# Destination of the weight-magnitude pass in a raw Bass gated cross-attention and ternary-FFN kernel

A Trainium2 kernel in raw Bass, reviewed for correctness before it was run.

## The reference

~~~python
import numpy as np
import jax
import jax.numpy as jnp
def _softmax(x, axis=-1):
    return jax.nn.softmax(x, axis=axis)
def _gelu(x):
    return jax.nn.gelu(x, approximate=True)
def _silu(x):
    return jax.nn.silu(x)
def _sigmoid(x):
    return jax.nn.sigmoid(x)
def _layernorm(x, axis=-1, eps=1e-05):
    m = jnp.mean(x, axis=axis, keepdims=True)
    v = jnp.var(x, axis=axis, keepdims=True)
    return (x - m) / jnp.sqrt(v + eps)
def _scatter_add(tgt, idx, src, axis=0):
    return tgt.at[idx].add(src)
def _segment_sum(src, seg, n):
    return jax.ops.segment_sum(src, seg, n)
kernel_name = 'mk_flamingo_gated_d1_seqx_r4_6d3a7f'
def setup_inputs(seed: int=0):
    np.random.seed(seed)
    _w = jnp.asarray
    def _rec_inputs():
        import jax
        import jax.numpy as jnp
        _rk = jax.random.key(seed)
        x = -0.0002928 + 1 * jax.random.normal(jax.random.fold_in(_rk, 1), (16, 128, 256), jnp.float32)
        _lenS = 128 - jax.random.randint(jax.random.fold_in(_rk, 7), (16,), 0, max(1, 128 // 4) + 1, jnp.int32)
        _lenS2 = 128 - jax.random.randint(jax.random.fold_in(_rk, 8), (16,), 0, max(1, 128 // 4) + 1, jnp.int32)
        _ctx_1024P = jax.random.normal(jax.random.fold_in(_rk, 11), (16, 16, 256), jnp.float32)
        _ctx_1024c = jax.random.dirichlet(jax.random.fold_in(_rk, 511), 0.3 * jnp.ones((16,), jnp.float32), (16, 128))
        _ctx_1024t = jnp.einsum('bsk,bkd->bsd', _ctx_1024c, _ctx_1024P)
        _ctx_1024t = _ctx_1024t * jax.lax.rsqrt(jnp.mean(jnp.square(_ctx_1024t)) + 1e-12) * 0.953939
        ctx_1024 = -1.39393e-06 + 0.999914 * (_ctx_1024t + 0.3 * jax.random.normal(jax.random.fold_in(_rk, 611), (16, 128, 256), jnp.float32))
        _g = jax.random.normal(jax.random.fold_in(_rk, 9001), (2, 1), jnp.float32)
        _g = jnp.sign(_g) * jnp.maximum(jnp.abs(_g), 1.0) + (_g == 0) * 1.0
        g_xattn = _g[0]
        g_ffn = _g[1]
        return (x, ctx_1024, g_xattn, g_ffn)
    x, ctx_1024, g_xattn, g_ffn = _rec_inputs()
    def _L0_xattn_setup():
        import jax, jax.numpy as jnp
        import numpy as np
        N_HEADS = 16
        D_MODEL = 256
        D_K = D_MODEL // N_HEADS
        key = jax.random.key(seed)
        ks = jax.random.split(key, 7)
        B, S = (2, 512)
        scale = 1.0 / np.sqrt(D_MODEL)
        return {'q': jax.random.normal(ks[0], (B, S, D_MODEL), dtype=jnp.float32), 'k': jax.random.normal(ks[1], (B, S, D_MODEL), dtype=jnp.float32), 'v': jax.random.normal(ks[2], (B, S, D_MODEL), dtype=jnp.float32), 'Wq': jax.random.normal(ks[3], (D_MODEL, D_MODEL), dtype=jnp.float32) * scale, 'Wk': jax.random.normal(ks[4], (D_MODEL, D_MODEL), dtype=jnp.float32) * scale, 'Wv': jax.random.normal(ks[5], (D_MODEL, D_MODEL), dtype=jnp.float32) * scale, 'Wo': jax.random.normal(ks[6], (D_MODEL, D_MODEL), dtype=jnp.float32) * scale}
    _L0_xattn_all = _L0_xattn_setup()
    _L0_xattn_in = {k: v for k, v in _L0_xattn_all.items() if k in ('Wq', 'Wk', 'Wv', 'Wo')}
    del _L0_xattn_all
    def _L0_ffn_setup():
        import jax, jax.numpy as jnp
        import numpy as np
        B, S, D_MODEL, D_HIDDEN = (4, 512, 256, 1024)
        def act_quant(x):
            scale = 127.0 / jnp.clip(jnp.max(jnp.abs(x), axis=-1, keepdims=True), 1e-05)
            return jnp.clip(jnp.round(x * scale), -128, 127) / scale
        def weight_quant(w):
            scale = 1.0 / jnp.clip(jnp.mean(jnp.abs(w)), 1e-05)
            return jnp.clip(jnp.round(w * scale), -1, 1) / scale
        def bit_linear(x, w):
            xq = x + jax.lax.stop_gradient(act_quant(x) - x)
            wq = w + jax.lax.stop_gradient(weight_quant(w) - w)
            return jnp.einsum('bsd,hd->bsh', xq, wq)
        def depthwise_conv1d(x_bcl, w, b):
            y = jax.lax.conv_general_dilated(x_bcl, w, window_strides=(1,), padding=[(1, 1)], dimension_numbers=('NCH', 'OIH', 'NCH'), feature_group_count=x_bcl.shape[1])
            return y + b[None, :, None]
        key = jax.random.key(seed)
        ks = jax.random.split(key, 5)
        lim1 = 1.0 / np.sqrt(D_MODEL)
        lim2 = 1.0 / np.sqrt(D_HIDDEN)
        limc = 1.0 / np.sqrt(3.0)
        return {'x': jax.random.normal(ks[0], (B, S, D_MODEL), dtype=jnp.float32), 'w1': jax.random.uniform(ks[1], (D_HIDDEN, D_MODEL), jnp.float32, -lim1, lim1), 'conv_w': jax.random.uniform(ks[2], (D_HIDDEN, 1, 3), jnp.float32, -limc, limc), 'conv_b': jax.random.uniform(ks[3], (D_HIDDEN,), jnp.float32, -limc, limc), 'w2': jax.random.uniform(ks[4], (D_MODEL, D_HIDDEN), jnp.float32, -lim2, lim2)}
    _L0_ffn_all = _L0_ffn_setup()
    _L0_ffn_in = {k: v for k, v in _L0_ffn_all.items() if k in ('w1', 'conv_w', 'conv_b', 'w2')}
    del _L0_ffn_all
    return {'x': x, 'ctx_1024': ctx_1024, 'g_xattn': g_xattn, 'g_ffn': g_ffn, 'L0_xattn_Wq': _L0_xattn_in['Wq'], 'L0_xattn_Wk': _L0_xattn_in['Wk'], 'L0_xattn_Wv': _L0_xattn_in['Wv'], 'L0_xattn_Wo': _L0_xattn_in['Wo'], 'L0_ffn_w1': _L0_ffn_in['w1'], 'L0_ffn_conv_w': _L0_ffn_in['conv_w'], 'L0_ffn_conv_b': _L0_ffn_in['conv_b'], 'L0_ffn_w2': _L0_ffn_in['w2']}
def reference(x, ctx_1024, g_xattn, g_ffn, L0_xattn_Wq, L0_xattn_Wk, L0_xattn_Wv, L0_xattn_Wo, L0_ffn_w1, L0_ffn_conv_w, L0_ffn_conv_b, L0_ffn_w2):
    import jax
    import jax.numpy as jnp
    def _L0_xattn_ref(q, k, v, Wq, Wk, Wv, Wo):
        import jax, jax.numpy as jnp
        import numpy as np
        N_HEADS = 16
        D_MODEL = 256
        D_K = D_MODEL // N_HEADS
        B, S, _ = q.shape
        def split_heads(x):
            return x.reshape(B, S, N_HEADS, D_K).transpose(0, 2, 1, 3)
        query = split_heads(q @ Wq.T)
        key_ = split_heads(k @ Wk.T)
        value = split_heads(v @ Wv.T)
        scores = jnp.einsum('bhqd,bhkd->bhqk', query, key_) / jnp.sqrt(jnp.asarray(D_K, dtype=query.dtype))
        attn_probs = jax.nn.softmax(scores, axis=-1)
        attn_out = jnp.einsum('bhqk,bhkd->bhqd', attn_probs, value)
        x = attn_out.transpose(0, 2, 1, 3).reshape(B, S, D_MODEL)
        return x @ Wo.T
    def _L0_ffn_ref(x, w1, conv_w, conv_b, w2):
        import jax, jax.numpy as jnp
        import numpy as np
        B, S, D_MODEL, D_HIDDEN = (4, 512, 256, 1024)
        def act_quant(x):
            scale = 127.0 / jnp.clip(jnp.max(jnp.abs(x), axis=-1, keepdims=True), 1e-05)
            return jnp.clip(jnp.round(x * scale), -128, 127) / scale
        def weight_quant(w):
            scale = 1.0 / jnp.clip(jnp.mean(jnp.abs(w)), 1e-05)
            return jnp.clip(jnp.round(w * scale), -1, 1) / scale
        def bit_linear(x, w):
            xq = x + jax.lax.stop_gradient(act_quant(x) - x)
            wq = w + jax.lax.stop_gradient(weight_quant(w) - w)
            return jnp.einsum('bsd,hd->bsh', xq, wq)
        def depthwise_conv1d(x_bcl, w, b):
            y = jax.lax.conv_general_dilated(x_bcl, w, window_strides=(1,), padding=[(1, 1)], dimension_numbers=('NCH', 'OIH', 'NCH'), feature_group_count=x_bcl.shape[1])
            return y + b[None, :, None]
        h = bit_linear(x, w1)
        h = depthwise_conv1d(h.transpose(0, 2, 1), conv_w, conv_b)
        h = h.transpose(0, 2, 1)
        h = jax.nn.silu(h)
        return bit_linear(h, w2)
    x = x + jnp.tanh(g_xattn[0]) * _L0_xattn_ref(_layernorm(x, axis=-1), ctx_1024, ctx_1024, L0_xattn_Wq, L0_xattn_Wk, L0_xattn_Wv, L0_xattn_Wo)
    x = x + jnp.tanh(g_ffn[0]) * _L0_ffn_ref(_layernorm(x, axis=-1), L0_ffn_w1, L0_ffn_conv_w, L0_ffn_conv_b, L0_ffn_w2)
    return x
_drawn_inputs = setup_inputs
def setup_inputs(seed=0):
    import zlib
    import numpy as np
    out = dict(_drawn_inputs(seed))
    spreads = {}
    factors = {}
    for name, (base, spread) in spreads.items():
        noise = np.random.default_rng([zlib.crc32(name.encode()), seed]).standard_normal(out[name].shape)
        drawn = base * np.exp(spread * noise) if base else spread * noise
        out[name] = jnp.asarray(drawn.astype(out[name].dtype))
    for name, factor in factors.items():
        out[name] = (out[name] * factor).astype(out[name].dtype)
    return out
~~~

## The kernel before

This version failed with a data race:

~~~text
RaceCondition: Single-core race (core 0)
WRITE(absw) without proper synchronization with prior op WRITE(absw) which is Activation instruction #8, but this WRITE is only synchronized with Activation instructions through #5.
Prior Instruction I-1590 : ACT Activation wait:S[w1_in]>=16 out=[dt.float32@absw_set:[[2048, 128], [1, 2048]], dt.float32@abs_sum_set:[[2, 128], [1, 1]]] in=[dt.float32@w1f_set:[[2048, 128], [1, 2048]], 0, 1, 0] func=ActivationFunctionType.Abs 
Current Instruction I-1592 : ACT Activation wait:S[w2_in]>=16 out=[dt.float32@absw_set:[[2048, 128], [1, 2048]], dt.float32@abs_sum_set+1:[[2, 128], [1, 1]]] in=[dt.float32@w2f_set:[[2048, 128], [1, 2048]], 0, 1, 0] func=ActivationFunctionType.Abs  update:S[abs_done]++1
~~~

~~~python
from contextlib import ExitStack
import concourse.bass as bass
from concourse import mybir
F32 = mybir.dt.float32
F32R = mybir.dt.float32r
BF16 = mybir.dt.bfloat16
ALU = mybir.AluOpType
ACT = mybir.ActivationFunctionType
AX = mybir.AxisListType
P = 128
NB = 16
D = 256
KD = D // P
NH = 16
DH = D // NH
HID = 1024
NC_ = HID // P
NG = 4
GH = NH // NG
ROW = P // NG
VW = DH + 1
PARTS = 3
SB = 4
GT = SB * P
NGRP = NB // SB
EPS_LN = 1e-5
EPS_Q = 1e-5
QMAX = 127.0
ROUND = 12582912.0
def wait(eng, sem, value):
    if isinstance(value, int) and value <= 0:
        return
    eng.wait_ge(sem, value)
def apart(eng, passed):
    eng.sem_inc(passed, 1)
def build(nc, x, ctxT, wqT, wkT, wvT, woT, w1T, w2T, cwb, gates, out):
    with ExitStack() as stack:
        def sb(name, shape, dt=F32):
            return stack.enter_context(nc.sbuf_tensor(name, shape, dt))
        def ps(name, cols):
            return stack.enter_context(nc.psum_tensor(name, [P, cols], F32))
        def sem(name):
            return stack.enter_context(nc.semaphore(name))
        ident = sb("ident", [P, P])
        ident16 = sb("ident16", [P, P], BF16)
        ones = sb("ones", [P, P])
        head_mask = sb("head_mask", [P, 2])
        pick = sb("pick", [P, GH])
        pick_w = sb("pick_w", [P, GH * P], BF16)
        minus_half = sb("minus_half", [P, 1])
        minus_round = sb("minus_round", [P, 1])
        plus_round = sb("plus_round", [P, 1])
        wq = sb("wq", [P, KD * D])
        wk = sb("wk", [P, KD * D])
        wv = sb("wv", [P, KD * D])
        wo = sb("wo", [P, KD * D])
        w1f = sb("w1f", [P, KD * HID])
        w2f = sb("w2f", [P, NC_ * D])
        w1q = sb("w1q", [P, KD * HID], BF16)
        w2q = sb("w2q", [P, NC_ * D], BF16)
        conv = sb("conv", [P, 4 * NC_])
        gate_row = sb("gate_row", [1, 2])
        gate = sb("gate", [P, 2])
        absw = sb("absw", [P, KD * HID])
        abs_sum = sb("abs_sum", [P, 2])
        w_mean = sb("w_mean", [P, 2])
        w_scale = sb("w_scale", [P, 2])
        w_deq = sb("w_deq", [P, 2])
        xin = [sb(f"xin{i}", [P, D]) for i in range(2)]
        cin = [sb(f"cin{i}", [P, KD * P]) for i in range(2)]
        xres = sb("xres", [P, NB * D])
        stats1 = sb("stats1", [P, 6])
        mv1 = sb("mv1", [P, 2])
        var1 = sb("var1", [P, 1])
        rstd1 = sb("rstd1", [P, 1])
        xn = [sb(f"xn{i}", [P, D]) for i in range(2)]
        xnT = sb("xnT", [P, KD * P])
        QT = [sb(f"QT{i}", [P, KD * P]) for i in range(2)]
        KT = [sb(f"KT{i}", [P, KD * 2 * P]) for i in range(2)]
        QTr = sb("QTr", [P, KD * P], F32R)
        KTr = sb("KTr", [P, KD * 2 * P], F32R)
        V = [sb(f"V{i}", [P, NH * VW]) for i in range(2)]
        smax = sb("smax", [P, NH])
        negmax = sb("negmax", [P, P], BF16)
        maxT = [sb(f"maxT{i}", [P, P], BF16) for i in range(2)]
        prob = [sb(f"prob{g}", [P, GH * P]) for g in range(NG)]
        rden = sb("rden", [P, NH])
        att = sb("att", [P, D])
        attT = sb("attT", [P, KD * P])
        stats2 = sb("stats2", [P, 6])
        mv2 = sb("mv2", [P, 2])
        var2 = sb("var2", [P, 1])
        rstd2 = sb("rstd2", [P, 1])
        xn2 = sb("xn2", [P, D])
        qa = sb("qa", [P, 4])
        xdq = sb("xdq", [P, D])
        xrest = sb("xrest", [P, D])
        xpart = sb("xpart", [P, PARTS * D], BF16)
        xqT = sb("xqT", [P, PARTS * KD * NB * P], BF16)
        y = [sb(f"y{i}", [P, GT]) for i in range(2)]
        z = [sb(f"z{i}", [P, NC_ * GT]) for i in range(2)]
        zmax = sb("zmax", [P, 4])
        zdeq = [sb(f"zdeq{i}", [P, 1]) for i in range(2)]
        zq = sb("zq", [P, HID])
        zqT = [sb(f"zqT{i}", [P, HID], BF16) for i in range(2)]
        ps_max = [ps(f"ps_max{i}", 512) for i in range(2)]
        ps_score = ps("ps_score", 1024)
        ps_proj = ps("ps_proj", 1024)
        ps_av = ps("ps_av", 512)
        ps_out = ps("ps_out", 512)
        ps_k, ps_v = ps_proj[:, 0:256], ps_proj[:, 256:512]
        ps_xT, ps_q = ps_proj[:, 512:768], ps_proj[:, 768:1024]
        ps_maxT = ps_proj[:, 512:576].bitcast(BF16)
        ps_aT, ps_o = ps_out[:, 0:256], ps_out[:, 256:512]
        ps_xqT = ps_out[:, 0:PARTS * KD * P // 2].bitcast(BF16)
        ps_setup = ps_av[:, 0:4]
        ps_z, ps_zq = ps_score, ps_proj
        ps_f = [ps_av[:, 0:D], ps_out[:, 0:D]]
        ident_zero, ident_done, ident16_done, const_done = (
            sem("ident_zero"), sem("ident_done"), sem("ident16_done"), sem("const_done"))
        pick_done, pick_w_done, negmax_zero, v_ones = (
            sem("pick_done"), sem("pick_w_done"), sem("negmax_zero"), sem("v_ones"))
        x_in = [sem(f"x_in{i}") for i in range(2)]
        c_in = [sem(f"c_in{i}") for i in range(2)]
        wk_in, wv_in, wq_in, wo_in = sem("wk_in"), sem("wv_in"), sem("wq_in"), sem("wo_in")
        small_in, gate_in, xres_in, w1_in, w2_in = (
            sem("small_in"), sem("gate_in"), sem("xres_in"), sem("w1_in"), sem("w2_in"))
        abs_done, sums_ready, gate_ready, gate_done = (
            sem("abs_done"), sem("sums_ready"), sem("gate_ready"), sem("gate_done"))
        mean_done, scale_done, deq_done, wq1_step, wq2_step = (
            sem("mean_done"), sem("scale_done"), sem("deq_done"), sem("wq1_step"), sem("wq2_step"))
        st1_done, mv1_done, var1_done, rstd1_done, xn_done = (
            sem("st1_done"), sem("mv1_done"), sem("var1_done"), sem("rstd1_done"), sem("xn_done"))
        xT_ready, xT_done, kv_ready, k_done, v_done, q_ready, q_done = (
            sem("xT_ready"), sem("xT_done"), sem("kv_ready"), sem("k_done"), sem("v_done"), sem("q_ready"), sem("q_done"))
        kr_done, qr_done, max_ready, max_done, neg_hi, neg_done, mT_ready, mT_done = (
            sem("kr_done"), sem("qr_done"), sem("max_ready"), sem("max_done"), sem("neg_hi"),
            sem("neg_done"), sem("mT_ready"), sem("mT_done"))
        score_ready, exp_done, av_ready, rden_done, att_done, aT_ready, aT_done, o_ready = (
            sem("score_ready"), sem("exp_done"), sem("av_ready"), sem("rden_done"), sem("att_done"),
            sem("aT_ready"), sem("aT_done"), sem("o_ready"))
        x1_done, st2_done, mv2_done, var2_done, rstd2_done, xn2_done, qa_step, round_done, xdq_done = (
            sem("x1_done"), sem("st2_done"), sem("mv2_done"), sem("var2_done"), sem("rstd2_done"),
            sem("xn2_done"), sem("qa_step"), sem("round_done"), sem("xdq_done"))
        hi_done, rest_step, parts_done, xq_ready, xq_done = (
            sem("hi_done"), sem("rest_step"), sem("parts_done"), sem("xq_ready"), sem("xq_done"))
        h_ready, tap1_done, tap0_done, conv_done, z_done = (
            sem("h_ready"), sem("tap1_done"), sem("tap0_done"), sem("conv_done"), sem("z_done"))
        zT_ready, zmax_step, zs_done, zdeq_done, zq_done, zqT_ready, zqT_done, f_ready, res_done = (
            sem("zT_ready"), sem("zmax_step"), sem("zs_done"), sem("zdeq_done"), sem("zq_done"),
            sem("zqT_ready"), sem("zqT_done"), sem("f_ready"), sem("res_done"))
        gp_passed, dve_passed = sem("gp_passed"), sem("dve_passed")
        stored, const_ones, mask_done, rest_mid = (
            sem("stored"), sem("const_ones"), sem("mask_done"), sem("rest_mid"))
        block = stack.enter_context(nc.Block())
        def loads(b, p):
            return 8 * (b - p) + 16
        @block.sync
        def _(sp):
            def load_x(b, p):
                wait(sp, xn_done, b - 1)
                sp.dma_start(xin[p][:, :], x[bass.ds(b * P, P), :]).then_inc(x_in[p], 16)
            def load_c(b, p):
                wait(sp, kv_ready, b - 1)
                sp.dma_start(cin[p][:, :], ctxT[bass.ds(b * P, P), :]).then_inc(c_in[p], 16)
            load_x(0, 0)
            load_c(0, 0)
            tiled = "(k p) n -> p k n"
            sp.dma_start(wk[:, :].rearrange("p (k n) -> p k n", k=KD), wkT.rearrange(tiled, p=P)).then_inc(wk_in, 16)
            sp.dma_start(wv[:, :].rearrange("p (k n) -> p k n", k=KD), wvT.rearrange(tiled, p=P)).then_inc(wv_in, 16)
            sp.dma_start(wq[:, :].rearrange("p (k n) -> p k n", k=KD), wqT.rearrange(tiled, p=P)).then_inc(wq_in, 16)
            load_x(1, 1)
            load_c(1, 1)
            sp.dma_start(conv[:, :], cwb).then_inc(small_in, 16)
            sp.dma_start(gate_row[:, :], gates).then_inc(gate_in, 16)
            sp.dma_start(wo[:, :].rearrange("p (k n) -> p k n", k=KD), woT.rearrange(tiled, p=P)).then_inc(wo_in, 16)
            sp.dma_start(xres[:, :].rearrange("p (b n) -> p b n", b=NB),
                         x.rearrange("(b p) n -> p b n", p=P)).then_inc(xres_in, 16)
            sp.dma_start(w1f[:, :].rearrange("p (k n) -> p k n", k=KD), w1T.rearrange(tiled, p=P)).then_inc(w1_in, 16)
            sp.dma_start(w2f[:, :].rearrange("p (k n) -> p k n", k=NC_), w2T.rearrange(tiled, p=P)).then_inc(w2_in, 16)
            with sp.Fori(2, NB - 1, 2) as i:
                for p in range(2):
                    load_x(i + p, p)
                    load_c(i + p, p)
            with sp.Fori(0, NB) as v:
                sp.wait_ge(res_done, v + 1)
                sp.dma_start(out[bass.ds(v * P, P), :], xres[:, bass.ds(v * D, D)]).then_inc(stored, 16)
            sp.wait_ge(stored, 16 * NB)
        @block.gpsimd
        def _(gp):
            gp.memset(ident[:, :], 0.0).then_inc(ident_zero, 1)
            gp.memset(minus_half[:, :], -0.5).then_inc(const_done, 1)
            gp.memset(minus_round[:, :], -ROUND).then_inc(const_done, 1)
            gp.memset(plus_round[:, :], ROUND).then_inc(const_done, 1)
            gp.wait_ge(ident_zero, 1)
            gp.affine_select(out=ident[:, :], in_=ident[:, :], compare_op=ALU.not_equal, fill=1.0, base=0,
                             pattern=[[-1, P]], channel_multiplier=1).then_inc(ident_done, 1)
            gp.wait_ge(const_done, 1)
            def inv_std(b, mv, var, rstd, mv_done, var_done, rstd_done):
                gp.wait_ge(mv_done, b + 1)
                apart(gp, gp_passed)
                gp.tensor_scalar(var[:, :], mv[:, 1:2], EPS_LN, None, ALU.add).then_inc(var_done, 1)
                gp.wait_ge(var_done, b + 1)
                gp.tensor_tensor(rstd[:, :], var[:, :], minus_half[:, :], ALU.pow).then_inc(rstd_done, 1)
            def inv_std1(b):
                inv_std(b, mv1, var1, rstd1, mv1_done, var1_done, rstd1_done)
            def inv_std2(b):
                inv_std(b, mv2, var2, rstd2, mv2_done, var2_done, rstd2_done)
            def round_qk(b, p):
                gp.wait_ge(k_done, b + 1)
                wait(gp, max_ready, NG * b)
                apart(gp, gp_passed)
                gp.tensor_copy(KTr[:, :], KT[p][:, :]).then_inc(kr_done, 1)
                gp.wait_ge(q_done, b + 1)
                apart(gp, gp_passed)
                gp.tensor_copy(QTr[:, :], QT[p][:, :]).then_inc(qr_done, 1)
            def split(b):
                hi, mid, lo = (xpart[:, i * D:(i + 1) * D] for i in range(PARTS))
                gp.wait_ge(hi_done, b + 1)
                gp.tensor_tensor(xrest[:, :], xdq[:, :], hi, ALU.subtract).then_inc(rest_step, 1)
                gp.wait_ge(rest_step, b + 1)
                apart(gp, gp_passed)
                gp.tensor_copy(mid, xrest[:, :]).then_inc(rest_mid, 1)
                gp.wait_ge(rest_mid, b + 1)
                gp.tensor_tensor(lo, xrest[:, :], mid, ALU.subtract).then_inc(parts_done, 1)
            def step(b, p, a=True, ln=True, c=True):
                if c:
                    inv_std2(b - 1)
                if ln:
                    inv_std1(b + 2)
                if a:
                    round_qk(b + 1, 1 - p)
                if c:
                    split(b - 1)
            inv_std1(0)
            inv_std1(1)
            round_qk(0, 0)
            step(0, 0, c=False)
            step(1, 1)
            with gp.Fori(2, NB - 3, 2) as i:
                step(i, 0)
                step(i + 1, 1)
            step(NB - 2, 0, ln=False)
            def ternary(wf, wt, i, step_done):
                gp.wait_ge(scale_done, 1)
                gp.tensor_scalar(wf[:, :], wf[:, :], w_scale[:, i:i + 1], 1.0, ALU.mult, ALU.min).then_inc(step_done, 1)
                gp.wait_ge(step_done, 1)
                gp.tensor_scalar(wf[:, :], wf[:, :], -1.0, ROUND, ALU.max, ALU.add).then_inc(step_done, 1)
                gp.wait_ge(step_done, 2)
                gp.tensor_scalar(wt[:, :], wf[:, :], ROUND, None, ALU.subtract).then_inc(step_done, 1)
            ternary(w1f, w1q, 0, wq1_step)
            step(NB - 1, 1, a=False, ln=False)
            inv_std2(NB - 1)
            split(NB - 1)
            ternary(w2f, w2q, 1, wq2_step)
        @block.tensor
        def _(pe):
            def x_transpose(b, p):
                pe.wait_ge(xn_done, b + 1)
                wait(pe, mT_done, b)
                for t in range(KD):
                    mm = pe.transpose(ps_xT[:, t * P:(t + 1) * P], xn[p][:, t * P:(t + 1) * P], ident[:, :])
                mm.then_inc(xT_ready, 1)
            def project_kv(b, p):
                pe.wait_ge(c_in[p], loads(b, p))
                wait(pe, v_done, b)
                for t in range(KD):
                    for k in range(KD):
                        mm = pe.matmul(ps_k[:, t * P:(t + 1) * P], wk[:, k * D + t * P:k * D + (t + 1) * P],
                                       cin[p][:, k * P:(k + 1) * P], start=(k == 0), stop=(k == KD - 1))
                for k in range(KD):
                    mm = pe.matmul(ps_v, cin[p][:, k * P:(k + 1) * P], wv[:, k * D:(k + 1) * D],
                                   start=(k == 0), stop=(k == KD - 1))
                mm.then_inc(kv_ready, 1)
            def project_q(b):
                pe.wait_ge(xT_done, b + 1)
                for t in range(KD):
                    for k in range(KD):
                        mm = pe.matmul(ps_q[:, t * P:(t + 1) * P], wq[:, k * D + t * P:k * D + (t + 1) * P],
                                       xnT[:, k * P:(k + 1) * P], start=(k == 0), stop=(k == KD - 1))
                mm.then_inc(q_ready, 1)
            def row_scores(b, g):
                pe.wait_ge(kr_done, b + 1)
                pe.wait_ge(qr_done, b + 1)
                wait(pe, max_done, NG * b + g - 1)
                rows = slice(g * ROW, (g + 1) * ROW)
                for t in range(KD):
                    mm = pe.matmul(ps_max[g % 2][:, t * 2 * P:(t + 1) * 2 * P], QTr[rows, t * P:(t + 1) * P],
                                   KTr[rows, t * 2 * P:(t + 1) * 2 * P], start=True, stop=True)
                mm.then_inc(max_ready, 1)
            def max_transpose(b):
                pe.wait_ge(neg_done, b + 1)
                pe.wait_ge(q_done, b + 1)
                pe.transpose(ps_maxT, negmax[:, :], ident16[:, :]).then_inc(mT_ready, 1)
            def scores(b, p, g):
                pe.wait_ge(k_done, b + 1)
                pe.wait_ge(q_done, b + 1)
                pe.wait_ge(mT_done, b + 1)
                wait(pe, exp_done, NG * b + g - 1)
                rows = slice(g * ROW, (g + 1) * ROW)
                for j in range(GH):
                    t = j // 2
                    o = ps_score[:, (g % 2) * 512 + j * P:(g % 2) * 512 + (j + 1) * P]
                    pe.matmul(o, KT[p][rows, j * P:(j + 1) * P], QT[p][rows, t * P:(t + 1) * P],
                              start=True, stop=False)
                    mm = pe.matmul(o, pick_w[rows, j * P:(j + 1) * P], maxT[p][rows, :], start=False, stop=True)
                mm.then_inc(score_ready, 1)
            def weigh(b, p, g):
                pe.wait_ge(exp_done, NG * b + g + 1)
                if g == 0:
                    pe.wait_ge(v_done, b + 1)
                    wait(pe, att_done, b)
                for j in range(GH):
                    h = 8 * (j // 2) + 2 * g + j % 2
                    mm = pe.matmul(ps_av[:, h * VW:(h + 1) * VW], prob[g][:, j * P:(j + 1) * P],
                                   V[p][:, h * VW:(h + 1) * VW], start=True, stop=True)
                mm.then_inc(av_ready, 1)
            def att_transpose(b):
                pe.wait_ge(att_done, b + 1)
                wait(pe, xq_done, b)
                for t in range(KD):
                    mm = pe.transpose(ps_aT[:, t * P:(t + 1) * P], att[:, t * P:(t + 1) * P], ident[:, :])
                mm.then_inc(aT_ready, 1)
            def project_out(b):
                pe.wait_ge(aT_done, b + 1)
                for t in range(KD):
                    mm = pe.matmul(ps_o, attT[:, t * P:(t + 1) * P], wo[:, t * D:(t + 1) * D],
                                   start=(t == 0), stop=(t == KD - 1))
                mm.then_inc(o_ready, 1)
            def part_transpose(b):
                pe.wait_ge(parts_done, b + 1)
                for i in range(PARTS * KD):
                    mm = pe.transpose(ps_xqT[:, i * P:(i + 1) * P], xpart[:, i * P:(i + 1) * P], ident16[:, :])
                mm.then_inc(xq_ready, 1)
            def step(b, p, a=True, c=True):
                n, np_ = b + 1, 1 - p
                if a:
                    x_transpose(n, np_)
                    project_kv(n, np_)
                scores(b, p, 0)
                if a:
                    project_q(n)
                scores(b, p, 1)
                weigh(b, p, 0)
                if a:
                    row_scores(n, 0)
                scores(b, p, 2)
                weigh(b, p, 1)
                if a:
                    row_scores(n, 1)
                scores(b, p, 3)
                if c:
                    part_transpose(b - 1)
                weigh(b, p, 2)
                if a:
                    row_scores(n, 2)
                weigh(b, p, 3)
                if a:
                    row_scores(n, 3)
                att_transpose(b)
                if a:
                    max_transpose(n)
                project_out(b)
            pe.wait_ge(ident_done, 1)
            x_transpose(0, 0)
            pe.wait_ge(wk_in, 16)
            pe.wait_ge(wv_in, 16)
            project_kv(0, 0)
            pe.wait_ge(wq_in, 16)
            project_q(0)
            for g in range(NG):
                row_scores(0, g)
            pe.wait_ge(gate_in, 16)
            pe.wait_ge(const_ones, 1)
            pe.matmul(ps_setup[:, 0:2], ones[0:1, :], gate_row[:, :], start=True, stop=True).then_inc(gate_ready, 1)
            pe.wait_ge(ident16_done, 1)
            max_transpose(0)
            pe.wait_ge(pick_w_done, 1)
            pe.wait_ge(v_ones, 2)
            pe.wait_ge(wo_in, 16)
            pe.wait_ge(abs_done, 1)
            pe.wait_ge(gate_done, 1)
            pe.matmul(ps_setup[:, 2:4], ones[:, :], abs_sum[:, :], start=True, stop=True).then_inc(sums_ready, 1)
            pe.wait_ge(mean_done, 1)
            step(0, 0, c=False)
            step(1, 1)
            with pe.Fori(2, NB - 3, 2) as i:
                step(i, 0)
                step(i + 1, 1)
            step(NB - 2, 0)
            step(NB - 1, 1, a=False)
            part_transpose(NB - 1)
            def hidden(G, c):
                u = NC_ * G + c
                pe.wait_ge(conv_done, u + 1)
                for i in range(PARTS):
                    for k in range(KD):
                        mm = pe.matmul(ps_max[c % 2][:, :], w1q[:, k * HID + c * P:k * HID + (c + 1) * P],
                                       xqT[:, bass.ds((i * KD + k) * NB * P + G * GT, GT)],
                                       start=(i == 0 and k == 0), stop=(i == PARTS - 1 and k == KD - 1))
                mm.then_inc(h_ready, 1)
            def z_transpose(G, q, j):
                if j == 0:
                    pe.wait_ge(z_done, NC_ * G + NC_)
                for c in range(NC_):
                    mm = pe.transpose(ps_z[:, c * P:(c + 1) * P], z[q][:, c * GT + j * P:c * GT + (j + 1) * P],
                                      ident[:, :])
                mm.then_inc(zT_ready, 1)
            def zq_transpose(G, j):
                pe.wait_ge(zq_done, SB * G + j + 1)
                for c in range(NC_):
                    mm = pe.transpose(ps_zq[:, c * P:(c + 1) * P], zq[:, c * P:(c + 1) * P], ident[:, :])
                mm.then_inc(zqT_ready, 1)
            def project_down(G, j):
                pe.wait_ge(zqT_done, SB * G + j + 1)
                for c in range(NC_):
                    mm = pe.matmul(ps_f[j % 2], zqT[j % 2][:, c * P:(c + 1) * P], w2q[:, c * D:(c + 1) * D],
                                   start=(c == 0), stop=(c == NC_ - 1))
                mm.then_inc(f_ready, 1)
            def tokens(G, q, H=None):
                for j in range(SB):
                    z_transpose(G, q, j)
                    if H is not None:
                        hidden(H, 2 * j)
                        hidden(H, 2 * j + 1)
                    if j > 0:
                        project_down(G, j - 1)
                    zq_transpose(G, j)
                project_down(G, SB - 1)
            pe.wait_ge(xq_done, NB)
            pe.wait_ge(wq1_step, 3)
            pe.wait_ge(wq2_step, 3)
            with pe.Fori(0, NGRP - 1, 2) as G:
                for c in range(NC_):
                    hidden(G, c)
                tokens(G, 0, G + 1)
                tokens(G + 1, 1)
        @block.scalar
        def _(act):
            def x_copy(b):
                act.wait_ge(xT_ready, b + 1)
                act.activation(xnT[:, :], ps_xT, ACT.Copy).then_inc(xT_done, 1)
            def kv_copy(b, p):
                act.wait_ge(kv_ready, b + 1)
                wait(act, score_ready, NG * (b - 1))
                wait(act, kr_done, b - 1)
                for e in range(2):
                    ac = act.activation(KT[p][:, :].rearrange("p (t e k) -> p t e k", t=KD, e=2)[:, :, e, :],
                                        ps_k.rearrange("p (t k) -> p t k", t=KD), ACT.Copy,
                                        scale=head_mask[:, e:e + 1])
                ac.then_inc(k_done, 1)
                wait(act, av_ready, NG * (b - 1))
                act.activation(V[p][:, :].rearrange("p (h w) -> p h w", w=VW)[:, :, 0:DH],
                               ps_v.rearrange("p (h w) -> p h w", w=DH), ACT.Copy).then_inc(v_done, 1)
            def q_copy(b, p):
                act.wait_ge(q_ready, b + 1)
                wait(act, qr_done, b - 1)
                act.activation(QT[p][:, :], ps_q, ACT.Copy).then_inc(q_done, 1)
            def max_copy(b, p):
                act.wait_ge(mT_ready, b + 1)
                act.activation(maxT[p][:, :], ps_maxT, ACT.Copy).then_inc(mT_done, 1)
            def exponent(b, g):
                act.wait_ge(score_ready, NG * b + g + 1)
                wait(act, av_ready, NG * (b - 1) + g + 1)
                act.activation(prob[g][:, :], ps_score[:, (g % 2) * 512:(g % 2 + 1) * 512], ACT.Exp,
                               scale=DH ** -0.5).then_inc(exp_done, 1)
            def att_copy(b):
                act.wait_ge(aT_ready, b + 1)
                wait(act, o_ready, b)
                act.activation(attT[:, :], ps_aT, ACT.Copy).then_inc(aT_done, 1)
            def step(b, p, a=True):
                n, np_ = b + 1, 1 - p
                if a:
                    x_copy(n)
                    kv_copy(n, np_)
                exponent(b, 0)
                if a:
                    q_copy(n, np_)
                for g in range(1, NG):
                    exponent(b, g)
                att_copy(b)
                if a:
                    max_copy(n, np_)
            x_copy(0)
            act.wait_ge(mask_done, 1)
            act.wait_ge(v_ones, 2)
            kv_copy(0, 0)
            q_copy(0, 0)
            act.wait_ge(gate_ready, 1)
            act.activation(gate[:, :], ps_setup[:, 0:2], ACT.Tanh).then_inc(gate_done, 1)
            max_copy(0, 0)
            act.wait_ge(w1_in, 16)
            act.activation(absw[:, :], w1f[:, :], ACT.Abs, accum_out=abs_sum[:, 0:1])
            act.wait_ge(w2_in, 16)
            act.activation(absw[:, :], w2f[:, :], ACT.Abs, accum_out=abs_sum[:, 1:2]).then_inc(abs_done, 1)
            step(0, 0)
            step(1, 1)
            with act.Fori(2, NB - 3, 2) as i:
                step(i, 0)
                step(i + 1, 1)
            step(NB - 2, 0)
            step(NB - 1, 1, a=False)
            def middle_tap(H, c):
                act.wait_ge(h_ready, NC_ * H + c + 1)
                act.activation(y[c % 2][:, :], ps_max[c % 2][:, :], ACT.Identity, bias=conv[:, 4 * c + 3:4 * c + 4],
                               scale=conv[:, 4 * c + 1:4 * c + 2]).then_inc(tap1_done, 1)
            def silu(H, q, c):
                act.wait_ge(conv_done, NC_ * H + c + 3)
                act.activation(z[q][:, c * GT:(c + 1) * GT], y[c % 2][:, :], ACT.Silu).then_inc(z_done, 1)
            def quantise(G, j):
                act.wait_ge(zs_done, SB * G + j + 1)
                act.activation(zq[:, :], ps_z[:, :], ACT.Identity, bias=plus_round[:, :],
                               scale=zmax[:, 2:3]).then_inc(zq_done, 1)
            def quantised_copy(G, j):
                act.wait_ge(zqT_ready, SB * G + j + 1)
                act.activation(zqT[j % 2][:, :], ps_zq[:, :], ACT.Identity,
                               bias=minus_round[:, :]).then_inc(zqT_done, 1)
            def tokens(G, H=None, r=0):
                for j in range(SB):
                    if H is not None:
                        middle_tap(H, 2 * j)
                        middle_tap(H, 2 * j + 1)
                        silu(H, r, 2 * j)
                    quantise(G, j)
                    if H is not None:
                        silu(H, r, 2 * j + 1)
                    quantised_copy(G, j)
            act.wait_ge(const_done, 3)
            act.wait_ge(small_in, 16)
            with act.Fori(0, NGRP - 1, 2) as G:
                for c in range(0, NC_, 2):
                    middle_tap(G, c)
                    middle_tap(G, c + 1)
                    silu(G, 0, c)
                    silu(G, 0, c + 1)
                tokens(G, G + 1, 1)
                tokens(G + 1)
        @block.vector
        def _(dve):
            def at(b):
                return xres[:, bass.ds(b * D, D)]
            def norm_stats1(b, p):
                dve.wait_ge(x_in[p], loads(b, p))
                dve.bn_stats(stats1[:, :], xin[p][:, :]).then_inc(st1_done, 1)
                dve.wait_ge(st1_done, b + 1)
                apart(dve, dve_passed)
                dve.bn_aggr(mv1[:, :], stats1[:, :]).then_inc(mv1_done, 1)
            def norm1(b, p):
                dve.wait_ge(rstd1_done, b + 1)
                wait(dve, xT_ready, b - 1)
                dve.tensor_scalar(xn[p][:, :], xin[p][:, :], mv1[:, 0:1], rstd1[:, :],
                                  ALU.subtract, ALU.mult).then_inc(xn_done, 1)
            def row_max(b, g):
                dve.wait_ge(max_ready, NG * b + g + 1)
                dve.tensor_reduce(smax[:, g * GH:(g + 1) * GH],
                                  ps_max[g % 2][:, :].rearrange("p (j k) -> p j k", j=GH),
                                  AX.X, ALU.max).then_inc(max_done, 1)
            def negate_max(b):
                cols = negmax[:, :].rearrange("p (g r) -> p g r", r=ROW)
                sm = smax[:, :].rearrange("p (g j) -> p g j", j=GH)
                dve.wait_ge(max_done, NG * (b + 1))
                wait(dve, mT_ready, b)
                dve.tensor_scalar(cols[:, :, 0:GH], sm, -1.0, None, ALU.mult).then_inc(neg_hi, 1)
                dve.wait_ge(neg_hi, b + 1)
                dve.scalar_tensor_tensor(cols[:, :, GH:2 * GH], sm, -1.0, cols[:, :, 0:GH],
                                         ALU.mult, ALU.subtract).then_inc(neg_done, 1)
            def normalise(b):
                av = ps_av[:, 0:NH * VW].rearrange("p (h w) -> p h w", w=VW)
                dve.wait_ge(av_ready, NG * (b + 1))
                dve.reciprocal(rden[:, :].unsqueeze(2), av[:, :, DH:VW]).then_inc(rden_done, 1)
                dve.wait_ge(rden_done, b + 1)
                wait(dve, aT_ready, b)
                dve.tensor_tensor(att[:, :].rearrange("p (h w) -> p h w", w=DH), av[:, :, 0:DH],
                                  rden[:, :].unsqueeze(2).broadcast_to([P, NH, DH]), ALU.mult).then_inc(att_done, 1)
            def residual1(b):
                dve.wait_ge(o_ready, b + 1)
                dve.scalar_tensor_tensor(at(b), ps_o, gate[:, 0:1], at(b), ALU.mult, ALU.add).then_inc(x1_done, 1)
                dve.wait_ge(x1_done, b + 1)
                apart(dve, dve_passed)
                dve.bn_stats(stats2[:, :], at(b)).then_inc(st2_done, 1)
                dve.wait_ge(st2_done, b + 1)
                apart(dve, dve_passed)
                dve.bn_aggr(mv2[:, :], stats2[:, :]).then_inc(mv2_done, 1)
            def quantise1(b):
                dve.wait_ge(rstd2_done, b + 1)
                dve.tensor_scalar(xn2[:, :], at(b), mv2[:, 0:1], rstd2[:, :],
                                  ALU.subtract, ALU.mult).then_inc(xn2_done, 1)
                dve.wait_ge(xn2_done, b + 1)
                dve.tensor_reduce(qa[:, 0:1], xn2[:, :], AX.X, ALU.max,
                                  apply_absolute_value=True).then_inc(qa_step, 1)
                dve.wait_ge(qa_step, 4 * b + 1)
                dve.tensor_scalar(qa[:, 0:1], qa[:, 0:1], EPS_Q, None, ALU.max).then_inc(qa_step, 1)
                dve.wait_ge(qa_step, 4 * b + 2)
                dve.reciprocal(qa[:, 1:2], qa[:, 0:1]).then_inc(qa_step, 1)
                dve.tensor_scalar(qa[:, 3:4], qa[:, 0:1], 1.0 / QMAX, w_mean[:, 0:1], ALU.mult, ALU.mult)
                dve.wait_ge(qa_step, 4 * b + 3)
                dve.tensor_scalar(qa[:, 2:3], qa[:, 1:2], QMAX, None, ALU.mult).then_inc(qa_step, 1)
                dve.wait_ge(qa_step, 4 * b + 4)
                dve.tensor_scalar(xn2[:, :], xn2[:, :], qa[:, 2:3], ROUND, ALU.mult, ALU.add).then_inc(round_done, 1)
                dve.wait_ge(round_done, b + 1)
                wait(dve, parts_done, b)
                dve.tensor_scalar(xdq[:, :], xn2[:, :], ROUND, qa[:, 3:4],
                                  ALU.subtract, ALU.mult).then_inc(xdq_done, 1)
                dve.wait_ge(xdq_done, b + 1)
                wait(dve, xq_ready, b)
                dve.tensor_copy(xpart[:, 0:D], xdq[:, :]).then_inc(hi_done, 1)
            def part_copy(b):
                dve.wait_ge(xq_ready, b + 1)
                dve.tensor_copy(xqT[:, :].rearrange("p (i n) -> p i n", n=NB * P)[:, :, bass.ds(b * P, P)],
                                ps_xqT.rearrange("p (i n) -> p i n", n=P)).then_inc(xq_done, 1)
            def step(b, p, a=True, ln=True, c=True):
                n = b + 1
                if c:
                    residual1(b - 1)
                if ln:
                    norm_stats1(b + 2, p)
                if c:
                    quantise1(b - 1)
                if a:
                    row_max(n, 0)
                    row_max(n, 1)
                if c:
                    part_copy(b - 1)
                if a:
                    row_max(n, 2)
                    row_max(n, 3)
                normalise(b)
                if a:
                    negate_max(n)
                if ln:
                    norm1(b + 2, p)
            norm_stats1(0, 0)
            norm1(0, 0)
            norm_stats1(1, 1)
            norm1(1, 1)
            dve.memset(ones[:, :], 1.0).then_inc(const_ones, 1)
            dve.memset(negmax[:, :], 0.0).then_inc(negmax_zero, 1)
            for i in range(2):
                dve.memset(V[i][:, :].rearrange("p (h w) -> p h w", w=VW)[:, :, DH:VW], 1.0).then_inc(v_ones, 1)
            dve.wait_ge(ident_done, 1)
            dve.tensor_copy(ident16[:, :], ident[:, :]).then_inc(ident16_done, 1)
            dve.tensor_reduce(head_mask[:, :], ident[:, :].rearrange("p (g e d) -> p e g d", e=2, d=DH),
                              AX.XY, ALU.add).then_inc(mask_done, 1)
            dve.tensor_reduce(pick[:, :], ident[:, :].rearrange("p (g q s j) -> p q j g s", q=4, s=2, j=GH)[:, 0],
                              AX.XY, ALU.add).then_inc(pick_done, 1)
            dve.wait_ge(pick_done, 1)
            dve.wait_ge(const_ones, 1)
            for j in range(GH):
                ins = dve.tensor_scalar(pick_w[:, j * P:(j + 1) * P], ones[:, :], pick[:, j:j + 1], None, ALU.mult)
            ins.then_inc(pick_w_done, 1)
            for g in range(NG):
                row_max(0, g)
            dve.wait_ge(negmax_zero, 1)
            negate_max(0)
            dve.wait_ge(sums_ready, 1)
            dve.tensor_scalar(w_mean[:, :], ps_setup[:, 2:4], 1.0 / (HID * D), EPS_Q,
                              ALU.mult, ALU.max).then_inc(mean_done, 1)
            dve.wait_ge(mean_done, 1)
            dve.reciprocal(w_scale[:, :], w_mean[:, :]).then_inc(scale_done, 1)
            dve.wait_ge(gate_done, 1)
            dve.tensor_scalar(w_deq[:, 0:1], w_mean[:, 1:2], gate[:, 1:2], 1.0 / QMAX,
                              ALU.mult, ALU.mult).then_inc(deq_done, 1)
            dve.wait_ge(deq_done, 1)
            step(0, 0, c=False)
            dve.wait_ge(xres_in, 16)
            step(1, 1)
            with dve.Fori(2, NB - 3, 2) as i:
                step(i, 0)
                step(i + 1, 1)
            step(NB - 2, 0, ln=False)
            step(NB - 1, 1, a=False, ln=False)
            residual1(NB - 1)
            quantise1(NB - 1)
            part_copy(NB - 1)
            def outer_taps(H, c):
                u = NC_ * H + c
                h3 = ps_max[c % 2][:, :].rearrange("p (s n) -> p s n", n=P)
                y3 = y[c % 2][:, :].rearrange("p (s n) -> p s n", n=P)
                dve.wait_ge(tap1_done, u + 1)
                dve.scalar_tensor_tensor(y3[:, :, 1:P], h3[:, :, 0:P - 1], conv[:, 4 * c:4 * c + 1], y3[:, :, 1:P],
                                         ALU.mult, ALU.add).then_inc(tap0_done, 1)
                dve.wait_ge(tap0_done, u + 1)
                dve.scalar_tensor_tensor(y3[:, :, 0:P - 1], h3[:, :, 1:P], conv[:, 4 * c + 2:4 * c + 3],
                                         y3[:, :, 0:P - 1], ALU.mult, ALU.add).then_inc(conv_done, 1)
            def token_scale(G, j):
                v = SB * G + j
                dve.wait_ge(zT_ready, v + 1)
                dve.tensor_reduce(zmax[:, 0:1], ps_z[:, :], AX.X, ALU.max,
                                  apply_absolute_value=True).then_inc(zmax_step, 1)
                dve.wait_ge(zmax_step, 3 * v + 1)
                dve.tensor_scalar(zmax[:, 1:2], zmax[:, 0:1], EPS_Q, None, ALU.max).then_inc(zmax_step, 1)
                dve.wait_ge(zmax_step, 3 * v + 2)
                dve.reciprocal(zmax[:, 3:4], zmax[:, 1:2]).then_inc(zmax_step, 1)
                dve.tensor_scalar(zdeq[j % 2][:, :], zmax[:, 1:2], w_deq[:, 0:1], None, ALU.mult).then_inc(zdeq_done, 1)
                dve.wait_ge(zmax_step, 3 * v + 3)
                dve.tensor_scalar(zmax[:, 2:3], zmax[:, 3:4], QMAX, None, ALU.mult).then_inc(zs_done, 1)
            def residual2(G, j):
                v = SB * G + j
                dve.wait_ge(f_ready, v + 1)
                dve.wait_ge(zdeq_done, v + 1)
                dve.scalar_tensor_tensor(at(v), ps_f[j % 2], zdeq[j % 2][:, :], at(v),
                                         ALU.mult, ALU.add).then_inc(res_done, 1)
            def tokens(G, H=None):
                for j in range(SB):
                    token_scale(G, j)
                    if H is not None:
                        outer_taps(H, 2 * j)
                        outer_taps(H, 2 * j + 1)
                    if j > 0:
                        residual2(G, j - 1)
                residual2(G, SB - 1)
            dve.sem_inc(conv_done, 2)
            with dve.Fori(0, NGRP - 1, 2) as G:
                for c in range(NC_):
                    outer_taps(G, c)
                tokens(G, G + 1)
                tokens(G + 1)
def kernel(x, ctx_1024, g_xattn, g_ffn, L0_xattn_Wq, L0_xattn_Wk, L0_xattn_Wv, L0_xattn_Wo,
           L0_ffn_w1, L0_ffn_conv_w, L0_ffn_conv_b, L0_ffn_w2):
    import numpy as np
    import concourse.bacc as bacc
    from concourse.bass_utils import run_bass_kernel_spmd
    ctx = np.asarray(ctx_1024).reshape(NB, P, KD, P).transpose(0, 3, 2, 1)
    taps = np.asarray(L0_ffn_conv_w).reshape(NC_, P, 3).transpose(1, 0, 2)
    bias = np.asarray(L0_ffn_conv_b).reshape(NC_, P, 1).transpose(1, 0, 2)
    arrays = {
        "x": np.asarray(x).reshape(NB * P, D),
        "ctxT": ctx.reshape(NB * P, KD * P),
        "wqT": np.asarray(L0_xattn_Wq).T,
        "wkT": np.asarray(L0_xattn_Wk).T,
        "wvT": np.asarray(L0_xattn_Wv).T,
        "woT": np.asarray(L0_xattn_Wo).T,
        "w1T": np.asarray(L0_ffn_w1).T,
        "w2T": np.asarray(L0_ffn_w2).T,
        "cwb": np.concatenate([taps, bias], axis=2).reshape(P, 4 * NC_),
        "gates": np.concatenate([np.asarray(g_xattn), np.asarray(g_ffn)]).reshape(1, 2),
    }
    arrays = {k: np.ascontiguousarray(v) for k, v in arrays.items()}
    nc = bacc.Bacc("TRN2", target_bir_lowering=False, num_devices=1)
    aps = [nc.dram_tensor(k, v.shape, F32, kind="ExternalInput").ap() for k, v in arrays.items()]
    out = nc.dram_tensor("out", (NB * P, D), F32, kind="ExternalOutput").ap()
    build(nc, *aps, out)
    r = run_bass_kernel_spmd(nc, [arrays], core_ids=[0])
    return r.results[0]["out"].reshape(NB, P, D)
~~~

## The change

The kernel needs the mean absolute value of both FFN weight matrices before it can make them ternary, and takes the sums from two ScalarE Abs activations with `accum_out`. The elementwise results are not used, so they need only somewhere to land. The change drops the dedicated `absw` buffer and sends the two results to `z[0]` and `z[1]`, which stay idle until the FFN phase. Each activation then has its own destination, and 8 KiB per partition of SBUF is freed.

~~~diff
--- before.py
+++ after.py
@@ -60,9 +60,8 @@
         w2q = sb("w2q", [P, NC_ * D], BF16)
         conv = sb("conv", [P, 4 * NC_])
         gate_row = sb("gate_row", [1, 2])
         gate = sb("gate", [P, 2])
-        absw = sb("absw", [P, KD * HID])
         abs_sum = sb("abs_sum", [P, 2])
         w_mean = sb("w_mean", [P, 2])
         w_scale = sb("w_scale", [P, 2])
         w_deq = sb("w_deq", [P, 2])
@@ -489,11 +488,11 @@
             act.wait_ge(gate_ready, 1)
             act.activation(gate[:, :], ps_setup[:, 0:2], ACT.Tanh).then_inc(gate_done, 1)
             max_copy(0, 0)
             act.wait_ge(w1_in, 16)
-            act.activation(absw[:, :], w1f[:, :], ACT.Abs, accum_out=abs_sum[:, 0:1])
+            act.activation(z[0][:, 0:KD * HID], w1f[:, :], ACT.Abs, accum_out=abs_sum[:, 0:1])
             act.wait_ge(w2_in, 16)
-            act.activation(absw[:, :], w2f[:, :], ACT.Abs, accum_out=abs_sum[:, 1:2]).then_inc(abs_done, 1)
+            act.activation(z[1][:, 0:KD * HID], w2f[:, :], ACT.Abs, accum_out=abs_sum[:, 1:2]).then_inc(abs_done, 1)
             step(0, 0)
             step(1, 1)
             with act.Fori(2, NB - 3, 2) as i:
                 step(i, 0)
~~~

## The check

The check is the build for the chip, then a run in the instruction-level simulator with its race detector on. The run must end, and the outputs must be finite and agree with the reference within bounds. The ways it can end:

A. it passes
B. a data race: two accesses to the same memory (SBUF, PSUM or DRAM) that nothing orders, a PSUM bank conflict among them
C. a semaphore race: a wait that different increments can meet, or an increment or clear that is not ordered with a wait and can change what the wait sees
D. deadlock or hang: instructions wait on each other for ever, whether the build finds the cycle, the simulator stops, or the run times out
E. NaN or inf turns up in an output or on the way
F. wrong values: finite, but they differ from the reference by more than the check allows
G. a read of memory that was never written or still holds another tile's data, or an access out of bounds
H. the build refuses the kernel: no space, an operand or instruction that the hardware rules do not allow, or a check of the builder such as low-precision accumulation
I. the chip stops the program with an error

## The review, before the run

**The changed lines.** `z[i]` is [128, 4096] fp32, so `z[0][:, 0:KD * HID]` (2048 columns) is in bounds and matches `w1f` and `w2f`. The two Abs writes no longer share bytes, and their accumulators go to different columns of `abs_sum`. The first Abs has no increment. `abs_done` sits on the second, later in the same in-order queue, so it covers both for PE's `ones` × `abs_sum` matmul.

**Reuse of z.** The next writer is `silu`, also on ScalarE, so write-after-write on one engine must be closed again. PE executes `pe.wait_ge(abs_done, 1)` before `step(0, 0, c=False)`. ScalarE's `x_copy(1)` then waits for `xT_ready` 2 from that step, so ScalarE has observed both Abs instructions long before `silu`. PE reads z only after `z_done`. For group 2, `silu` rewrites `z[0]` after `quantise(1, ·)`, which follows PE's later transposes. Safe.

**w1f, w2f.** GpSimd rewrites them in place after `scale_done`, which descends from `sums_ready` and `abs_done`. Safe.

The former race stopped the run in setup, so the later phases need a trace as well.

**Attention PSUM.**
- `ps_xT`, `ps_q` and `ps_maxT` share a bank: `x_transpose` waits `mT_done`, `project_q` waits `xT_done`, `max_transpose` waits `q_done`.
- `ps_xqT` overlaps `ps_aT` and `ps_o`: `parts_done` comes after `residual1`, and `att_transpose` waits `xq_done`.
- `ps_score` is guarded by `exp_done >= 4b+g-1`, `ps_max` by `max_done >= 4b+g-1`, `ps_av` by `att_done`.

**Attention SBUF.** `KT`, `QT`, `V`, `prob` and `maxT` are reused only after the `score_ready`, `kr_done`, `qr_done` or `av_ready` count of their last reader. `xdq`, `xrest` and `xpart` are closed by `parts_done` and `xq_ready`. The `qa[:, 3:4]` write has no increment, but `qa_step >= 4b+4` comes from a later VectorE instruction.

**Counts.** Blocks 0, 1, the loop 2..13, then 14 and 15 match on all engines. `loads(b, p)` gives 16, 32, … with one load in flight per semaphore. `conv_done` starts at 2, so `hidden` number u needs taps u−2. `qa_step` gains 4 per block, `zmax_step` 3 per token tile.

**Deadlock.** `round_qk(b+1)` precedes `split(b-1)` on GpSimd, and PE needs them in that order. `row_max(n, 0)` and `row_max(n, 1)` precede `part_copy` on VectorE, so PE's `row_scores(n, 2)` can proceed. No cycle found.

**FFN.** `project_down(v)` never waits `res_done`, but `zqT_done(v)` descends from `token_scale(v)`, which follows `residual2(v-2)` on VectorE; the `ps_f` pair is safe. `zmax`, `zq` and `zqT` close through `zs_done`, `zq_done` and `zqT_ready`; `zdeq` closes through `zdeq_done` and `zmax_step`.

**Least trusted place.** `middle_tap(u)` writes `y[c % 2]`, which `silu(u-2)` read on the same engine. Ahead of `tokens(G, G + 1, 1)`, for c=2..7, `h_ready` depends on `conv_done`, not `z_done`, so no semaphore orders that read before the write. The other hazards on y are closed: `silu(u-2)` waited `conv_done >= u+1`, covering VectorE's taps and the older `middle_tap`. What remains is write-after-read in one queue. The Trainium skill's PSUM page calls the ScalarE queue strict FIFO, so the earlier read should precede the later write. The former report concerned two writes and does not show how the detector treats this pair.

**Layouts and numerics.** Head index `8*(j//2)+2*g+j%2` covers 0..15, and `pick` adds the high and low parts of the negated maximum. The three bf16 parts carry fp32 precision. Magic-number rounding is half-to-even, as in the reference, and clip before round gives the same ternary weights. Convolution taps stay inside each 128-token sample. `negmax` is zeroed and `V`'s ones column is set, so no unwritten bytes are read.

**Space.** SBUF use is about 155 KiB per partition and PSUM uses eight banks.

Chances: A 76%, B 13%, C 2%, D 3%, E 1%, F 3%, G 1%, H 1%, I 0%.

Forecast: A

## The result

The version failed with a data race.

~~~text
RaceCondition: Single-core race (core 0)
WRITE(y0) without proper synchronization with prior op READ(y0) which is Activation instruction #182, but this WRITE is only synchronized with Activation instructions through #181.
Prior Instruction I-1809 : ACT Activation wait:S[conv_done]>=R[Activation_tmp_1806] out=[dt.float32@z0_set:[[4096, 128], [1, 512]]] in=[dt.float32@y0_set:[[512, 128], [1, 512]], 0, 1, 0] func=ActivationFunctionType.Silu  update:S[z_done]++1
Current Instruction I-1815 : ACT Activation wait:S[h_ready]>=R[Activation_tmp_1806] out=[dt.float32@y0_set:[[512, 128], [1, 512]]] in=[dt.float32@ps_max0_set:[[512, 128], [1, 512]], dt.float32@conv_set+11:[[32, 128], [1, 1]], dt.float32@conv_set+9:[[32, 128], [1, 1]], 0] func=ActivationFunctionType.Identity  update:S[tap1_done]++1
~~~

## The repair

A later version passed the same check. Against the failing version:

~~~diff
--- before.py
+++ after.py
@@ -26,6 +26,7 @@
 EPS_LN = 1e-5
 EPS_Q = 1e-5
 QMAX = 127.0
+NY = 4
 ROUND = 12582912.0
 def wait(eng, sem, value):
     if isinstance(value, int) and value <= 0:
@@ -96,7 +97,7 @@
         xrest = sb("xrest", [P, D])
         xpart = sb("xpart", [P, PARTS * D], BF16)
         xqT = sb("xqT", [P, PARTS * KD * NB * P], BF16)
-        y = [sb(f"y{i}", [P, GT]) for i in range(2)]
+        y = [sb(f"y{i}", [P, GT]) for i in range(NY)]
         z = [sb(f"z{i}", [P, NC_ * GT]) for i in range(2)]
         zmax = sb("zmax", [P, 4])
         zdeq = [sb(f"zdeq{i}", [P, 1]) for i in range(2)]
@@ -400,7 +401,7 @@
                 mm.then_inc(h_ready, 1)
             def z_transpose(G, q, j):
                 if j == 0:
-                    pe.wait_ge(z_done, NC_ * G + NC_)
+                    pe.wait_ge(z_done, NC_ * G + NC_ + NY)
                 for c in range(NC_):
                     mm = pe.transpose(ps_z[:, c * P:(c + 1) * P], z[q][:, c * GT + j * P:c * GT + (j + 1) * P],
                                       ident[:, :])
@@ -500,12 +501,13 @@
             step(NB - 2, 0)
             step(NB - 1, 1, a=False)
             def middle_tap(H, c):
+                act.wait_ge(z_done, NC_ * H + c + 1)
                 act.wait_ge(h_ready, NC_ * H + c + 1)
-                act.activation(y[c % 2][:, :], ps_max[c % 2][:, :], ACT.Identity, bias=conv[:, 4 * c + 3:4 * c + 4],
+                act.activation(y[c % NY][:, :], ps_max[c % 2][:, :], ACT.Identity, bias=conv[:, 4 * c + 3:4 * c + 4],
                                scale=conv[:, 4 * c + 1:4 * c + 2]).then_inc(tap1_done, 1)
             def silu(H, q, c):
                 act.wait_ge(conv_done, NC_ * H + c + 3)
-                act.activation(z[q][:, c * GT:(c + 1) * GT], y[c % 2][:, :], ACT.Silu).then_inc(z_done, 1)
+                act.activation(z[q][:, c * GT:(c + 1) * GT], y[c % NY][:, :], ACT.Silu).then_inc(z_done, 1)
             def quantise(G, j):
                 act.wait_ge(zs_done, SB * G + j + 1)
                 act.activation(zq[:, :], ps_z[:, :], ACT.Identity, bias=plus_round[:, :],
@@ -526,6 +528,7 @@
                     quantised_copy(G, j)
             act.wait_ge(const_done, 3)
             act.wait_ge(small_in, 16)
+            act.sem_inc(z_done, NY)
             with act.Fori(0, NGRP - 1, 2) as G:
                 for c in range(0, NC_, 2):
                     middle_tap(G, c)
@@ -674,7 +677,7 @@
             def outer_taps(H, c):
                 u = NC_ * H + c
                 h3 = ps_max[c % 2][:, :].rearrange("p (s n) -> p s n", n=P)
-                y3 = y[c % 2][:, :].rearrange("p (s n) -> p s n", n=P)
+                y3 = y[c % NY][:, :].rearrange("p (s n) -> p s n", n=P)
                 dve.wait_ge(tap1_done, u + 1)
                 dve.scalar_tensor_tensor(y3[:, :, 1:P], h3[:, :, 0:P - 1], conv[:, 4 * c:4 * c + 1], y3[:, :, 1:P],
                                          ALU.mult, ALU.add).then_inc(tap0_done, 1)
~~~

## Which parts matter

Each of these was run through the same check:

- only the part of the repair at lines 29 to 29 (from `ROUND = 12582912.0`) of the failing version: failed with a data race, as before
- the repair without its part at lines 99 to 99 (from `y = [sb(f"y{i}", [P, GT]) for i in range(2)]`) of the failing version: was refused by the build ("IndexError: list index out of range /   line 744, in kernel: build(nc, *aps, out) /   line 438, in build: @block.scalar")
- the repair without its part at lines 403 to 403 (from `pe.wait_ge(z_done, NC_ * G + NC_)`) of the failing version: failed with a data race ("RaceCondition: Single-core race (core 0) / READ(z0) without proper synchronization with prior op WRITE(z0) which is Activation instruction #190, but this READ is only synchronized with Activation instructions through #189. / Prior Instruction I-1840 : ACT Activation wait:S[conv_done]>=R[Activation_tmp_1837] out=[dt.float32@z0_set+2048:[[4096, 128], [1, 512]]] in=[dt.float32@y0_set:[[512, 128], [1, 512]], 0, 1, 0] func=ActivationFunctionType.Silu  update:S[z_done]++1")
- the repair without its part at lines 503 to 504 (from `act.wait_ge(h_ready, NC_ * H + c + 1)`) of the failing version: failed with a data race, as before
- the repair without its part at lines 508 to 508 (from `act.activation(z[q][:, c * GT:(c + 1) * GT], y[c % 2][:, :], ACT.Silu)`) of the failing version: failed with a data race, as before
- the repair without its part at lines 529 to 677 (from `with act.Fori(0, NGRP - 1, 2) as G:`) of the failing version: deadlocked ("DeadlockException: Deadlock detected! / simulate(): machine quiescent with 19 timeline(s) still parked — deadlock: /   core 0 I-1178: parked on DeviceAcquire { device: Engine { engine: PE, component: WAIT_STAGE }, role: OTHER, parts: DeviceParts { mask: 65535, mode: 0 } }")

## Why

**The fault.** Two buffers hold the hidden tile: `y = [sb(f"y{i}", [P, GT]) for i in range(2)]`. `middle_tap` writes `y[c % 2][:, :]`, VectorE adds the outer taps, and `silu` reads the buffer. Two tiles later `middle_tap` writes the same buffer. Writer and earlier reader are both on ScalarE, and for the reported pair no wait proves that the read has completed.

**The numbers in the message.**
- ScalarE issues nine activations in setup. That puts the first Abs at #8, as in the earlier report.
- The fifteen steps with `a=True` have 11 activations each, and the last step has 5. The total is 9 + 165 + 5 = 179.
- In the first trip of the FFN loop, `middle_tap` c=0 is #180, c=1 is #181, `silu` c=0 is #182, `silu` c=1 is #183 and `middle_tap` c=2 is #184.
- The current instruction reads `conv_set+11` and `conv_set+9`, which are 4c+3 and 4c+1 for c=2.

So #184 overwrites `y0` after #182 read it.

**What #184 has observed.**
- Its wait `h_ready >= 3` leads to `hidden` c=2, which waits `conv_done >= 3`. With `dve.sem_inc(conv_done, 2)` that proves the taps of tile 0, hence #180.
- The wait of #183, `conv_done >= 4`, proves the taps of tile 1, hence #181.
- Completion of #182 is signalled only by `z_done`, which ScalarE never waits on.

This gives "through #181". The message fits a checker that accepts semaphores and does not accept queue order as proof of completion.

**Relation to the change.** The redirected Abs outputs are not involved and are kept in the passing version. The lines on `y` were already there. The earlier run stopped at #9 and never reached them.

**The repair.** The ordering comes from `act.wait_ge(z_done, NC_ * H + c + 1)` together with `act.sem_inc(z_done, NY)`. With u = 8H + c, a start value of 4 means that u − 3 silus are complete, the last being `silu` u−4. That is the previous reader of `y[c % NY]`. This is a real completion wait, so it cures the missing order and does not merely silence the report.

**What the runs of parts decide.**
- `NY = 4` alone changes nothing.
- Without lines 503–504, `middle_tap` keeps `y[c % 2]` and has no wait, and the race returns.
- Without line 508, `silu` reads `y[c % 2]` while the producers use four buffers, and a race remains. By the code, `middle_tap` c=4 would then rewrite `y0` with `silu` c=2 unproved.
- Without line 403, `z_done >= 8` proves only four silus, because the count starts at 4. The message names #190, which by the same count is `silu` c=4. #189 is `middle_tap` c=5, proved through `hidden` c=7 and `conv_done >= 8`.
- Lines 529–677 join the initial increment with the VectorE index. Without the increment, the first `middle_tap` waits `z_done >= 1`. The only increments come from `silu`, which stands later in the same ScalarE queue. This explains the deadlock.

**Not settled.** No run tries two buffers with the waits. By the arithmetic, `NY = 2` with the rest of the repair also orders `silu` u−2 before `middle_tap` u, and every such `silu` stands earlier in the queue. That would be the smaller repair, not run. Four buffers would then only give the wait more slack.

## On a chip

Harm on a chip is doubtful and not shown. The Trainium skill's PSUM page calls the ScalarE queue strict FIFO, and in the code at least one other activation always stands between the `silu` read and the `middle_tap` write, but nothing shown measures a write after a read on ScalarE. The checker's objection is certain; a wrong result on silicon is not.

## The review in hindsight

The review named the exact pair as its least trusted place, and found that "no semaphore orders that read before the write". It then chose A and left B at 13%.

The step that went wrong is "The Trainium skill's PSUM page calls the ScalarE queue strict FIFO, so the earlier read should precede the later write." The forecast relied on it as if the race detector took queue order as ordering.

The report printed with the kernel already spoke against that. There a ScalarE write was refused against an earlier ScalarE write, with the words "only synchronized with Activation instructions through #5". Queue order had not counted between two ScalarE instructions. The review set this aside with "does not show how the detector treats this pair", although queue order alone would have given "through #8" there.

The code pointed the same way. VectorE waits on its own semaphores before it touches what it has just written, as in `dve.wait_ge(xdq_done, b + 1)` and `dve.wait_ge(tap0_done, u + 1)`, and `z_done` has no waiter on ScalarE.

The review's own closing of the Abs writes against `silu`, "write-after-write on one engine must be closed again", applied the strict rule. The pair on `y` needed the same rule.

## What to carry to other kernels

When a race report names two instructions of one engine, list every buffer that ScalarE, VectorE or GpSimd rewrites after its own read or write, and for each find the wait or explicit drain that proves the earlier instruction complete. Queue order did not satisfy this checker for a write after a write, nor for a write after a read. A fix that lets the run go further can expose code that was never reached, so audit the later phases by the rule of the first report. When a semaphore is given a starting credit, check every other wait on it, and raise each one that must still prove the same work: here one unraised threshold brought a new race, and leaving out the part that holds the credit ended in a deadlock.
